# A change to a kernel

A Trainium2 kernel in raw Bass. Each change is traced through the code before it is run; then its result is given, and at the end why.

## The inputs

From the reference program:

~~~python
kernel_name = 'mk_adaln_ffn_d1_seqx_r2_35e75b'
~~~

The reference program's inputs, by name, type and shape:

~~~text
x: float32 [2, 2048, 512]
cond_1024: float32 [2, 512]
L0_cond_Wq: float32 [512, 512]
L0_cond_bq: float32 [512]
L0_cond_Wk: float32 [512, 512]
L0_cond_bk: float32 [512]
L0_cond_Wv: float32 [512, 512]
L0_cond_bv: float32 [512]
L0_cond_Wo: float32 [512, 512]
L0_cond_bo: float32 [512]
L0_ffn_wqkv: float32 [2, 512, 1536]
L0_ffn_q_scale: float32 [2, 64]
L0_ffn_k_scale: float32 [2, 64]
L0_ffn_wo: float32 [2, 512, 512]
L0_ffn_ln_g: float32 [2, 512]
L0_ffn_ln_b: float32 [2, 512]
L0_ffn_w1: float32 [2, 512, 2730]
L0_ffn_b1: float32 [2, 2730]
L0_ffn_w2: float32 [2, 1365, 512]
L0_ffn_b2: float32 [2, 512]
~~~

## The kernel

This version passes the check below. Parts that the changes do not touch are left out, as marked.

~~~python
from contextlib import ExitStack
import numpy as np
import concourse.bass as bass
from concourse import mybir
F32 = mybir.dt.float32
F32R = mybir.dt.float32r
I32 = mybir.dt.int32
ALU = mybir.AluOpType
ACT = mybir.ActivationFunctionType
AX_X = mybir.AxisListType.X
P = 128
QUAD = 4
RSQRT_SEED = float(0x5F3759DF)
MASKED = -1.0e37
START = 1
def rope_tables(n, dim, window):
    half = np.arange(0, dim, 2, dtype=np.float32)
    inv_freq = (np.float32(1.0) / np.power(np.float32(10000.0), half / np.float32(dim))).astype(np.float32)
    t = np.arange(n, dtype=np.float32)
    freqs = t[:, None] * inv_freq[None, :]
    base = (half + np.float32(0.4 * dim)) / np.float32(1.4 * dim)
# ... lines 22 to 34 left out
def adaln_ffn_program(nc, x, cond, wqT, bq, wk, bk, wvT, bv, woT, bo,
                      wqkv, q_scale, k_scale, wo, ln_g, ln_b, w1, b1, w2, b2, out):
    B, N, D = x.shape
    L, _, QKV = wqkv.shape
    HD = q_scale.shape[1]
# ... lines 40 to 42 left out
    CH = 16
    CHD = D // CH
    KT_ = D // P
    PAIRS = INNER // P
    TB = N // P
    TILES = B * TB
    BLOCKS = TILES // QUAD
    BPB = TB // QUAD
    HM = -(-HID // P)
    ROWS = [min(P, HID - m * P) for m in range(HM)]
    WIN = 3
    SLOTS = QUAD + WIN - 1
    HALF = D // 2
    BROWS = N + 1
    SROWS = B * BROWS + QUAD * P + 1
    CW = HALF + CH // 2
    assert HD * 2 == P and D == 4 * P and INNER == 4 * P and TB % QUAD == 0 and CHD * CH == D
# ... lines 60 to 63 left out
    head_of = (np.arange(D).reshape(KT_, P).T[:, :, None] // CHD == np.arange(CH)[None, None, :])
    headmask_dram = nc.inline_tensor(
        np.ascontiguousarray((head_of / np.sqrt(CHD)).astype(np.float32)).reshape(P, KT_ * CH), "headmask_const").ap()
    x_in = nc.dram_tensor("x_layer_in", (SROWS, D), F32).ap()
    x_mid = nc.dram_tensor("x_after_attention", (SROWS, D), F32).ap()
    x_rows = x.rearrange("b n d -> (b n) d")
    out_rows = out.rearrange("b n d -> (b n) d")
    ctx = ExitStack()
    sems = []
    def sem(name):
        sems.append(ctx.enter_context(nc.semaphore(name)))
        return sems[-1]
    def sb_in(stack):
        return lambda name, shape, dt=F32: stack.enter_context(nc.sbuf_tensor(name, shape, dt))
    def pair(sb, name, shape):
        return sb(name + "_hi", shape, F32R), sb(name + "_lo", shape, F32R)
    with ctx:
        sb = sb_in(ctx)
        ident = sb("ident", [P, P])
        f_last_cell = sb("f_last_cell", [P, 1])
        out_tiles = sb("out_tiles", [P, 2, D])
        bank = [ctx.enter_context(nc.psum_tensor(f"bank{i}", [P, 512], F32)) for i in range(2)]
        pt_banks = ctx.enter_context(nc.psum_tensor("bank23", [P, 2, 512], F32))
        bank += [pt_banks[:, 0, :], pt_banks[:, 1, :]]
        bank += [ctx.enter_context(nc.psum_tensor(f"bank{i}", [P, 512], F32)) for i in range(4, 8)]
        with ExitStack() as st:
            s = sb_in(st)
            c_wv = pair(s, "c_wv", [P, KT_, 2, CW])
            c_wo = pair(s, "c_wo", [P, KT_, D])
            c_wq = s("c_wq", [P, KT_, D])
            c_wk = s("c_wk", [P, KT_, D])
            c_wv_raw = s("c_wv_raw", [P, KT_, D])
            c_wo_raw = s("c_wo_raw", [P, KT_, D])
            c_cond = s("c_cond", [P, KT_, B])
            c_bq = s("c_bq", [P, KT_])
            c_bk = s("c_bk", [P, KT_])
            c_bk_wide = s("c_bk_wide", [P, KT_, P])
            c_headmask = s("c_headmask", [P, KT_, CH])
            c_bv = s("c_bv", [P, D])
            c_bo = s("c_bo", [P, D])
            c_qT = s("c_qT", [P, KT_, B])
            c_qblk = s("c_qblk", [P, KT_, B, CH])
            c_A = s("c_A", [P, KT_, B * CH])
            c_c = s("c_c", [P, B * CH])
            c_x = s("c_x", [P, QUAD, D])
            zero = s("zero", [P, D])
            c_xT = pair(s, "c_xT", [P, 2, KT_, P])
            c_att = s("c_att", [P, 2, CH])
            c_tmp = s("c_tmp", [P, 2, D])
            c_ctx = s("c_ctx", [P, 2, D])
            c_ctxT = pair(s, "c_ctxT", [P, 2, KT_, P])
        with ExitStack() as st:
# ... lines 116 to 122 left out
            a_h = s("a_h", [P, QUAD, D])
            a_res = s("a_res", [P, 2, D])
# ... lines 125 to 145 left out
        with ExitStack() as st:
            s = sb_in(st)
            f_h = s("f_h", [P, QUAD, D])
            f_res = s("f_res", [P, QUAD, D])
            f_x = s("f_x", [P, 2, D])
            f_stage1 = s("f_stage1", [P, 2, 2, KT_, P])
            f_stage2 = s("f_stage2", [P, 2, D])
            f_b2 = s("f_b2", [P, D])
            f_b1 = s("f_b1", [P, 2, HM])
            f_ln = s("f_ln", [P, 2, KT_])
            f_stats = s("f_stats", [P, QUAD, 6])
            f_mv = s("f_mv", [P, QUAD, 2])
            f_rs = s("f_rs", [P, 3, QUAD])
            f_w1 = pair(s, "f_w1", [P, KT_, 2 * HID])
            f_w2 = pair(s, "f_w2", [P, HM, D])
            f_hraw = s("f_hraw", [P, 2, QUAD * P])
            f_hT = pair(s, "f_hT", [P, 2, KT_, QUAD * P])
# ... lines 163 to 172 stand in the diff
        c_Ab_lo = sem("c_Ab_lo"); c_xT_mm = sem("c_xT_mm"); c_xT_hi = sem("c_xT_hi"); c_xT_lo = sem("c_xT_lo")
        c_v_mm = sem("c_v_mm"); c_att_add = sem("c_att_add"); c_att_set = sem("c_att_set"); c_v_biased = sem("c_v_biased")
        c_ctx_set = sem("c_ctx_set"); c_ctxT_mm = sem("c_ctxT_mm"); c_ctxT_hi = sem("c_ctxT_hi")
        c_ctxT_lo = sem("c_ctxT_lo"); c_o_mm = sem("c_o_mm"); c_o_set = sem("c_o_set")
        c_stored = [sem(f"c_stored{i}") for i in range(2)]
        a_const_in = sem("a_const_in"); a_scale_in = sem("a_scale_in"); a_rope_in = sem("a_rope_in")
        a_stage_in = [sem(f"a_stage_in{i}") for i in range(2)]
        a_w_hi = sem("a_w_hi"); a_w_lo = sem("a_w_lo"); a_rope_set = sem("a_rope_set"); a_carry_zero = sem("a_carry_zero")
        a_h_in = [sem(f"a_h_in{i}") for i in range(QUAD)]; a_res_in = [sem(f"a_res_in{i}") for i in range(2)]
        a_hT_mm = sem("a_hT_mm"); a_hT_hi = sem("a_hT_hi"); a_hT_lo = sem("a_hT_lo")
        a_q_mm = sem("a_q_mm"); a_k_mm = sem("a_k_mm"); a_v_mm = sem("a_v_mm")
        a_q_copied = sem("a_q_copied"); a_q_squared = sem("a_q_squared")
# ... lines 185 to 217 left out
        def load_shifted(sp, src, dst, row, done):
            sp.dma_start(dst[:, 0:HALF], src[bass.ds(row + 1, P), 0:HALF]).then_inc(done, 16)
            sp.dma_start(dst[:, HALF:D], src[bass.ds(row, P), HALF:D]).then_inc(done, 16)
        def load_shifted_block(eng, src, dst, row, done):
            for half, first in ((slice(0, HALF), row + 1), (slice(HALF, D), row)):
                eng.dma_start(dst[:, :, half], src[bass.ds(first, QUAD * P), half].rearrange("(j p) d -> p j d", p=P))\
# ... lines 224 to 235 left out
        SLOT = {0: 0, 1: 1, 2: 2, 3: 3, 4: 4, 5: 5, T01: 6, 6: 7, T23: 8, 7: 9, 8: 10, 9: 11, 10: 12}
        assert HM == 11 and BLOCKS % 2 == 0
        def pair_of(u, what):
            return 4 + 2 * ((SLOT[what] + u * len(SLOT)) % 2)
        def waits_end(eng):
            eng.sem_inc(waits_over[eng.engine], 1)
        def three_passes(pe, dst, w, m, start, stop):
            pe.matmul(dst, w[0], m[0], start=start, stop=False)
            pe.matmul(dst, w[0], m[1], start=False, stop=False)
            return pe.matmul(dst, w[1], m[0], start=False, stop=stop)
        ctx.enter_context(nc.allow_non_contiguous_dma(reason="small vectors laid along the partitions"))
        block = ctx.enter_context(nc.Block())
# ... lines 248 to 266 stand in the diff
                        sp.dma_start(scratch[b * BROWS:b * BROWS + 1, :], zero[0:1, :]).then_inc(pads_out, 16)
                    for r in range(QUAD):
                        sp.dma_start(scratch[B * BROWS + r * P:B * BROWS + (r + 1) * P, :], zero[:]).then_inc(pads_out, 16)
                    sp.dma_start(scratch[SROWS - 1:SROWS, :], zero[0:1, :]).then_inc(pads_out, 16)
                for b in range(B):
                    for blk in range(0, BPB):
                        tile0 = (b * BPB + blk) * QUAD
                        for j in range(QUAD):
                            sp.wait_ge(c_o_set, START + tile0 + j + 1)
                            sp.dma_start(x_in[bass.ds(b * BROWS + 1 + (blk * QUAD + j) * P, P), :],
                                         out_tiles[:, j % 2, :]).then_inc(c_stored[j % 2], 16)
                            nxt = (b * BPB + blk + 1) if b + 1 < B else (b * BPB) + (blk + 1) % BPB
                            sp.wait_ge(c_xT_mm, START + tile0 + j + 1)
                            sp.dma_start(c_x[:, j, :], x_rows[bass.ds((nxt * QUAD + j) * P, P), :])\
                              .then_inc(c_x_in[j], 16)
                for i in range(2):
                    sp.wait_ge(c_stored[i], START + TILES // 2 * 16)
                for j in range(QUAD):
                    sp.wait_ge(c_x_in[j], START + (BLOCKS + 1) * 16)
                sp.wait_ge(pads_out, START + 16 * 2 * (B + QUAD + 1))
            def attention(l):
# ... lines 288 to 318 left out
                for n, c in enumerate(W_ORDER):
# ... lines 320 to 325 left out
                    if n == 0:
                        sp.dma_start(a_rope[:], rope_dram.rearrange("p (t c d) -> p t c d", t=TB, c=4)).then_inc(a_rope_in, 16)
                        for w, v in ((0, q_scale), (2, k_scale)):
                            row = v[bass.ds(l, 1), :]
                            sp.dma_start(a_qk_scale[:, w, :], row.to_broadcast([P, HD])).then_inc(a_scale_in, 16)
                            sp.dma_start(a_qk_scale[:, w + 1, 0:HD // 2],
                                         row[:, HD // 2:HD].to_broadcast([P, HD // 2])).then_inc(a_scale_in, 16)
                            sp.dma_start(a_qk_scale[:, w + 1, HD // 2:HD],
                                         row[:, 0:HD // 2].to_broadcast([P, HD // 2])).then_inc(a_scale_in, 16)
# ... lines 335 to 356 left out
            def feed(l):
# ... lines 358 to 367 left out
                sp.sem_inc(a_over, 1)
                for w, v in ((0, ln_g), (1, ln_b)):
                    sp.dma_start(f_ln[:, w, :], v[bass.ds(l, 1), :].rearrange("a (k p) -> p (a k)", p=P)).then_inc(f_small_in, 16)
                for m in range(HM):
# ... lines 372 to 379 left out
                    if m == 0:
# ... lines 381 to 388 left out
                        sp.dma_start(f_b2[:], b2[bass.ds(l, 1), :].to_broadcast([P, D])).then_inc(f_small_in, 16)
                for blk in range(0, BLOCKS):
                    n = l * BLOCKS + blk
                    for j in range(QUAD):
                        sp.wait_ge(f_stored[j], START + n * 32)
                        sp.dma_start(f_res[:, j, :], x_mid[bass.ds(row_of(blk, j) + 1, P), :])\
                          .then_inc(f_res_in[j], 16)
                    for j in range(QUAD):
                        sp.wait_ge(f_res_step, START + 2 * (n * QUAD + j - 2 + 1) if j >= 2 else START + 2 * n * QUAD)
                        sp.dma_start(f_x[:, j % 2, :], x_rows[bass.ds((blk * QUAD + j) * P, P), :])\
                          .then_inc(f_x_in[j % 2], 16)
                    for j in range(QUAD):
                        sp.wait_ge(f_out_set, START + n * QUAD + j + 1)
# ... lines 402 to 408 stand in the diff
                feed(l)
            for i in range(QUAD):
                sp.wait_ge(f_stored[i], START + L * (BLOCKS * 32))
            sp.wait_ge(f_h_in, START + L * (BLOCKS + 1) * 32)
        @block.tensor
        def _(pe):
            def transpose_tile(dst, src):
                for k in range(KT_):
# ... lines 417 to 438 stand in the diff
                                   start=(m == 0), stop=(m == KT_ - 1))
                mm.then_inc(c_A_mm, 1)
                for b in range(B):
                    for blk in range(0, BPB):
                        t0 = (b * BPB + blk) * QUAD
                        n0 = b * BPB + blk
                        def x_T(j):
                            pe.wait_ge(c_x_in[j], START + (n0 + 1) * 16)
                            pe.wait_ge(c_xT_lo, START + t0 + j)
                            pe.wait_ge(c_xT_hi, START + t0 + j)
                            transpose_tile(bank[0], c_x[:, j, :]).then_inc(c_xT_mm, 1)
                        def v(j):
                            pe.wait_ge(c_xT_hi, START + t0 + j + 1)
                            pe.wait_ge(c_xT_lo, START + t0 + j + 1)
                            if j < 2:
                                pe.wait_ge(c_ctx_set, START + 2 * t0)
                            else:
                                pe.wait_ge(c_ctx_set, START + 2 * (t0 + j - 1))
                            for half in range(2):
                                for k in range(KT_):
                                    mm = three_passes(pe, bank[2 + 2 * (j % 2) + half][:, 0:CW],
                                                      [c_xT[i][:, j % 2, k, :] for i in range(2)],
                                                      [c_wv[i][:, k, half, :] for i in range(2)],
                                                      k == 0, k == KT_ - 1)
                                mm.then_inc(c_v_mm, 1)
                        def ctx_T(j):
                            pe.wait_ge(c_ctx_set, START + 2 * (t0 + j + 1))
                            pe.wait_ge(c_ctxT_lo, START + t0 + j)
                            pe.wait_ge(c_ctxT_hi, START + t0 + j)
                            transpose_tile(bank[1], c_ctx[:, j % 2, :]).then_inc(c_ctxT_mm, 1)
# ... lines 469 to 474 stand in the diff
                                pe.wait_ge(c_o_set, START + t0 + j - 1)
                            for k in range(KT_):
                                mm = three_passes(pe, bank[6 + j % 2][:],
# ... lines 478 to 488 stand in the diff
                        v(1)
                        ctx_T(0)
                        x_T(3)
                        v(2)
                        ctx_T(1)
                        o(0)
                        v(3)
                        ctx_T(2)
                        o(1)
                        ctx_T(3)
                        o(2)
                        o(3)
            def attention(l):
                G = l * TILES
                turn, work = bank[6], bank[7]
# ... lines 504 to 521 left out
                def project(which, x, done):
# ... lines 523 to 525 left out
                    for k in range(KT_):
                        mm = three_passes(pe, work[:], [a_hT[i][:, x % 2, k, :] for i in range(2)],
                                          [a_w[which][i][:, k, :] for i in range(2)], k == 0, k == KT_ - 1)
                    mm.then_inc(done, 1)
# ... lines 530 to 545 left out
                def project_out(x):
# ... lines 547 to 555 left out
                    for k in range(PAIRS):
                        mm = three_passes(pe, work[:], [a_OT[i][:, k, :] for i in range(2)],
                                          [a_w[3][i][:, k, :] for i in range(2)], k == 0, k == PAIRS - 1)
                    mm.then_inc(a_wo_mm, 1)
                def scores(x, i):
# ... lines 561 to 569 left out
                    for odd in range(2):
                        r = slice(odd * HD, odd * HD + HD)
                        three_passes(pe, bank[odd][:, 0:WIN * P], [a_QT[n][r, x % 2, i, :] for n in range(2)],
                                     [a_KT[n][r, i, j * P:(j + WIN) * P] for n in range(2)], True, True)\
                            .then_inc(a_S_mm, 1)
                def p_T(x, i):
                    pe.wait_ge(a_P_set, START + (G + x) * H + 2 * i + 2)
                    pe.wait_ge(a_PT_lo, START + (G + x) * PAIRS + i)
                    for odd in range(2):
                        for kb in range(WIN):
                            mm = pe.transpose(pt_banks[:, odd, kb * P:(kb + 1) * P],
                                              a_P[:, (2 * i + odd) % 4, kb * P:(kb + 1) * P], ident[:])
                    mm.then_inc(a_PT_mm, 1)
                def pv(x, i):
# ... lines 584 to 589 left out
                    for odd in range(2):
                        h = 2 * i + odd
                        for kb in range(WIN):
                            mm = three_passes(pe, bank[4 + odd][0:HD, i * P:(i + 1) * P],
# ... lines 594 to 596 left out
                    mm.then_inc(a_PV_mm, 1)
# ... lines 598 to 631 left out
            def feed(l):
                def h_T(k, dst):
                    for j in range(QUAD):
                        mm = pe.transpose(dst[:, j * P:(j + 1) * P], f_h[:, j, k * P:(k + 1) * P], ident[:])
                    mm.then_inc(f_hT_mm, 1)
                pe.wait_ge(f_h_normed, START + (l * (BLOCKS + 1) + 1) * QUAD)
                for k in range(KT_):
                    h_T(k, bank[4 + k])
                def one_block(blk, u):
                    n = l * BLOCKS + blk
                    nh = l * FHTS + (blk + 1) * KT_
                    def up(m):
# ... lines 644 to 650 left out
                        for which, dst, done in ((0, pair_of(u, m), f_a_mm), (1, pair_of(u, m) + 1, f_g_mm)):
# ... lines 652 to 654 left out
                            for k in range(KT_):
                                mm = three_passes(pe, bank[dst][0:ROWS[m], :],
                                                  [f_w1[i][:, k, c0:c0 + ROWS[m]] for i in range(2)],
                                                  [f_hT[i][:, u, k, :] for i in range(2)], k == 0, k == KT_ - 1)
                            mm.then_inc(done, 1)
                    def next_h_T(k):
# ... lines 661 to 665 left out
                        h_T(k, bank[pair_of(u, T01 if k == 0 else T23)])
                        h_T(k + 1, bank[pair_of(u, T01 if k == 0 else T23) + 1])
                    def down(m):
# ... lines 669 to 672 left out
                        for j in range(QUAD):
                            if m == 0:
                                pe.wait_ge(f_out_set, START + n * QUAD)
                            mm = three_passes(pe, bank[j][:],
                                              [f_u[i][0:ROWS[m], m % 2, j * P:(j + 1) * P] for i in range(2)],
                                              [f_w2[i][0:ROWS[m], m, :] for i in range(2)], m == 0, m == HM - 1)
                        mm.then_inc(f_w2_mm, 1)
                    for m in range(HM):
                        up(m)
                        if 1 <= m < HM - 1:
                            down(m - 1)
                        if m == 5:
                            next_h_T(0)
                        if m == 6:
                            next_h_T(2)
                    down(HM - 2)
                    down(HM - 1)
# ... lines 690 to 696 stand in the diff
                feed(l)
# ... lines 698 to 703 stand in the diff
                        for half in range(2):
                            cp = act.activation(c_wv[0][:, :, half, 0:HALF],
                                                c_wv_raw[:, :, half * HALF:(half + 1) * HALF], ACT.Copy)
                    else:
                        cp = act.activation(c_wo[0][:], c_wo_raw[:], ACT.Copy)
                    cp.then_inc(c_wvo_hi, 1)
                for b in range(B):
                    act.wait_ge(c_A_set, START + 1)
                    if b > 0:
                        act.wait_ge(c_v_mm, START + 2 * b * TB)
                    for half in range(2):
                        cp = act.activation(c_wv[0][:, :, half, HALF:CW],
                                            c_A[:, :, b * CH + half * (CH // 2):b * CH + (half + 1) * (CH // 2)], ACT.Copy)
                    cp.then_inc(c_Ab_hi, 1)
                    for blk in range(0, BPB):
                        t0 = (b * BPB + blk) * QUAD
                        def x_T(j):
                            act.wait_ge(c_xT_mm, START + t0 + j + 1)
                            act.wait_ge(c_v_mm, START + (2 * (t0 if j < 2 else t0 + j - 1)))
                            act.activation(c_xT[0][:, j % 2, :, :], bank[0][:].rearrange("p (k n) -> p k n", k=KT_),
                                           ACT.Copy).then_inc(c_xT_hi, 1)
                        def ctx_T(j):
                            act.wait_ge(c_ctxT_mm, START + t0 + j + 1)
# ... lines 727 to 733 stand in the diff
                        x_T(3)
                        ctx_T(1)
                        ctx_T(2)
                        ctx_T(3)
            def attention(l):
                G = l * TILES
                quarters = lambda ap: ap.rearrange("p (k n) -> p k n", k=4)
                turn, work = bank[6], bank[7]
                def square(which, x):
                    act.wait_ge((a_q_mm, a_k_mm)[which], START + G + x + 1)
                    act.wait_ge(a_ss_set, START + 2 * (G + x))
                    act.activation(a_sq[:, which, :], work[:], ACT.Square).then_inc((a_q_squared, a_k_squared)[which], 1)
                def q_copy(x):
                    act.wait_ge(a_q_rotated, START + G + x)
                    act.activation(a_qraw[:], work[:], ACT.Copy).then_inc(a_q_copied, 1)
                def k_copy(x):
                    act.wait_ge(a_k_rotated, START + G + x)
                    act.activation(a_kraw[:], work[:], ACT.Copy).then_inc(a_k_copied, 1)
                def h_T(x):
                    act.wait_ge(a_hT_mm, START + G + x + 1)
                    act.activation(a_hT[0][:, x % 2, :, :], quarters(turn[:]), ACT.Copy).then_inc(a_hT_hi, 1)
                def q_T(x):
                    act.wait_ge(a_QT_mm, START + G + x + 1)
                    act.activation(a_QT[0][:, x % 2, :, :], quarters(turn[:]), ACT.Copy).then_inc(a_QT_hi, 1)
                def k_T(x):
                    slot = x % QUAD + WIN - 1
                    act.wait_ge(a_KT_mm, START + G + x + 1)
                    act.activation(a_KT[0][:, :, slot * P:(slot + 1) * P], quarters(turn[:]), ACT.Copy).then_inc(a_KT_hi, 1)
                def value(x):
                    act.wait_ge(a_v_mm, START + G + x + 1)
                    act.activation(a_V[0][:, x % QUAD + WIN - 1, :], work[:], ACT.Copy).then_inc(a_V_hi, 1)
                def o_hi(x):
                    act.wait_ge(a_PV_mm, START + (G + x + 1) * PAIRS)
                    for odd in range(2):
                        act.activation(a_OT[0][odd * HD:odd * HD + HD, :, :], quarters(bank[4 + odd][0:HD, :]), ACT.Copy)\
                           .then_inc(a_O_hi, 1)
                def normalize(x, i):
                    act.wait_ge(a_inv_set, START + (G + x) * PAIRS + i + 1)
                    for h in (2 * i, 2 * i + 1):
                        act.activation(a_P[:, h % 4, :], a_P[:, h % 4, :], ACT.Copy, scale=a_inv[:, x % 2, h:h + 1])\
# ... lines 774 to 780 left out
                def p_T(x, i):
                    act.wait_ge(a_PT_mm, START + (G + x) * PAIRS + i + 1)
                    act.activation(a_PT[0][:], pt_banks[:, :, 0:WIN * P], ACT.Copy).then_inc(a_PT_hi, 1)
                def split(n):
                    act.wait_ge(a_stage_in[n % 2], START + (2 * l + n // 2 + 1) * 16)
                    act.activation(a_w[W_ORDER[n]][0][:], a_stage[n % 2][:], ACT.Copy).then_inc(a_w_hi, 1)
# ... lines 787 to 832 left out
            def feed(l):
                act.wait_ge(a_over, START + l + 1)
                for m in range(SPLIT_BY_ACT):
                    act.wait_ge(f_stage1_in[m % 2], START + (l * ((HM + 1 - m % 2) // 2) + m // 2 + 1) * 32)
                    for side in range(2):
                        act.activation(f_w1[0][:, :, side * HID + m * P:side * HID + m * P + ROWS[m]],
                                       f_stage1[:, m % 2, side, :, 0:ROWS[m]], ACT.Copy).then_inc(f_w1_step, 1)
                    act.wait_ge(f_stage2_in[m % 2], START + (l * ((HM + 1 - m % 2) // 2) + m // 2 + 1) * 16)
                    act.activation(f_w2[0][0:ROWS[m], m, :], f_stage2[0:ROWS[m], m % 2, :], ACT.Copy).then_inc(f_w2_hi, 1)
# ... lines 842 to 844 left out
                for k in range(KT_):
                    act.wait_ge(f_hT_raw, START + l * FHTS + k + 1)
                    act.activation(f_hT[0][:, 0, k, :], f_hraw[:, k % 2, :], ACT.Copy).then_inc(f_hT_hi, 1)
                def one_block(blk, u):
# ... lines 849 to 851 left out
                    def h_T(k):
# ... lines 853 to 855 left out
                        act.activation(f_hT[0][:, 1 - u, k, :], f_hraw[:, k % 2, :], ACT.Copy).then_inc(f_hT_hi, 1)
                    for m in range(HM):
                        act.wait_ge(f_g_mm, START + n * HM + m + 1)
                        act.wait_ge(f_u_raw, START + (n * HM + m - 1 if m >= 2 else n * HM))
                        act.activation(f_gate[0:ROWS[m], m % 2, :], bank[pair_of(u, m) + 1][0:ROWS[m], :], ACT.Gelu,
                                       bias=f_b1[0:ROWS[m], 1, m:m + 1]).then_inc(f_gelu, 1)
                        act.wait_ge(f_u_raw, START + n * HM + m + 1)
                        act.wait_ge(f_w2_mm, START + (n * HM + m - 1 if m >= 2 else n * HM))
                        act.activation(f_u[0][0:ROWS[m], m % 2, :], f_uraw[0:ROWS[m], m % 2, :], ACT.Copy)\
                           .then_inc(f_u_hi, 1)
                        if m == 5:
                            h_T(0)
                            h_T(1)
                        if m == 6:
                            h_T(2)
                            h_T(3)
# ... lines 872 to 878 stand in the diff
                feed(l)
        @block.vector
        def _(dve):
# ... lines 882 to 907 stand in the diff
                    for half in range(2):
                        lo = dve.tensor_tensor(c_wv[1][:, :, half, HALF:CW],
# ... lines 910 to 915 stand in the diff
                            dve.wait_ge(c_xT_hi, START + t0 + j + 1)
                            dve.tensor_tensor(c_xT[1][:, j % 2, :, :], bank[0][:].rearrange("p (k n) -> p k n", k=KT_),
                                              c_xT[0][:, j % 2, :, :], ALU.subtract).then_inc(c_xT_lo, 1)
                        def context(j):
                            dve.wait_ge(c_v_mm, START + 2 * (t0 + j + 1))
                            par = j % 2
                            vb = [bank[2 + 2 * par], bank[3 + 2 * par]]
                            for half in range(2):
                                hs = slice(half * (CH // 2), (half + 1) * (CH // 2))
                                dve.tensor_tensor(c_att[:, par, hs], vb[half][:, HALF:CW],
                                                  c_c[:, b * CH + half * (CH // 2):b * CH + (half + 1) * (CH // 2)],
                                                  ALU.add).then_inc(c_att_add, 1)
                            for half in range(2):
                                cs = slice(half * HALF, (half + 1) * HALF)
                                dve.tensor_tensor(c_tmp[:, par, cs], vb[half][:, 0:HALF], c_bv[:, cs], ALU.add)\
                                   .then_inc(c_v_biased, 1)
                            dve.wait_ge(c_att_add, START + 2 * (t0 + j + 1))
                            dve.tensor_scalar(c_att[:, par, :], c_att[:, par, :], 0.0, 1.0, ALU.max, ALU.min)\
                               .then_inc(c_att_set, 1)
                            dve.wait_ge(c_v_biased, START + 2 * (t0 + j + 1))
                            dve.wait_ge(c_att_set, START + t0 + j + 1)
                            dve.wait_ge(c_ctxT_mm, START + (t0 if j < 2 else t0 + j - 1))
                            dve.tensor_tensor(c_ctx[:, par, :].rearrange("p (h d) -> p h d", h=CH),
                                              c_tmp[:, par, :].rearrange("p (h d) -> p h d", h=CH),
                                              c_att[:, par, :].unsqueeze(2).to_broadcast([P, CH, CHD]), ALU.mult)\
                               .then_inc(c_ctx_set, 2)
                        def ctx_T(j):
                            dve.wait_ge(c_ctxT_hi, START + t0 + j + 1)
                            dve.tensor_tensor(c_ctxT[1][:, j % 2, :, :], bank[1][:].rearrange("p (k n) -> p k n", k=KT_),
                                              c_ctxT[0][:, j % 2, :, :], ALU.subtract).then_inc(c_ctxT_lo, 1)
                        def o(j):
# ... lines 947 to 953 stand in the diff
                        context(1)
                        ctx_T(0)
                        x_T(3)
                        context(2)
                        ctx_T(1)
                        o(0)
                        context(3)
                        ctx_T(2)
                        o(1)
                        ctx_T(3)
                        o(2)
                        o(3)
            def attention(l):
                G = l * TILES
                quarters = lambda ap: ap.rearrange("p (k n) -> p k n", k=4)
                turn, work = bank[6], bank[7]
# ... lines 970 to 974 left out
                def k_norm(x):
# ... lines 976 to 978 left out
                    dve.tensor_tensor(heads, heads, a_rs[:, H:2 * H].unsqueeze(2).to_broadcast([P, H, HD]), ALU.mult)\
                       .then_inc(a_k_normed, 1)
                def h_T(x):
                    dve.wait_ge(a_hT_hi, START + G + x + 1)
                    dve.tensor_tensor(a_hT[1][:, x % 2, :, :], quarters(turn[:]), a_hT[0][:, x % 2, :, :], ALU.subtract)\
                       .then_inc(a_hT_lo, 1)
                def q_T(x):
                    dve.wait_ge(a_QT_hi, START + G + x + 1)
                    dve.tensor_tensor(a_QT[1][:, x % 2, :, :], quarters(turn[:]), a_QT[0][:, x % 2, :, :], ALU.subtract).then_inc(a_QT_lo, 1)
                def k_T(x):
                    slot = x % QUAD + WIN - 1
                    dve.wait_ge(a_KT_hi, START + G + x + 1)
                    dve.tensor_tensor(a_KT[1][:, :, slot * P:(slot + 1) * P], quarters(turn[:]),
                                      a_KT[0][:, :, slot * P:(slot + 1) * P], ALU.subtract).then_inc(a_KT_lo, 1)
                def value(x):
                    slot = x % QUAD + WIN - 1
                    dve.wait_ge(a_V_hi, START + G + x + 1)
                    dve.tensor_tensor(a_V[1][:, slot, :], work[:], a_V[0][:, slot, :], ALU.subtract).then_inc(a_V_lo, 1)
                def mask_max(x, h):
# ... lines 998 to 1006 left out
                    dve.tensor_tensor_reduce(a_S[:, b, :], bank[b][:, 0:WIN * P], a_masks[:, min(x % TB, 2), :],
# ... lines 1008 to 1012 left out
                def p_T(x, i):
                    dve.wait_ge(a_PT_hi, START + (G + x) * PAIRS + i + 1)
                    dve.tensor_tensor(a_PT[1][:], pt_banks[:, :, 0:WIN * P], a_PT[0][:], ALU.subtract).then_inc(a_PT_lo, 1)
                def o_lo(x):
                    for odd in range(2):
                        r = slice(odd * HD, odd * HD + HD)
                        dve.wait_ge(a_O_hi, START + 2 * (G + x) + odd + 1)
                        dve.tensor_tensor(a_OT[1][r, :, :], quarters(bank[4 + odd][0:HD, :]), a_OT[0][r, :, :], ALU.subtract)\
# ... lines 1021 to 1026 left out
                def split(n):
                    dve.wait_ge(a_w_hi, START + 4 * l + n + 1)
                    dve.tensor_tensor(a_w[W_ORDER[n]][1][:], a_stage[n % 2][:], a_w[W_ORDER[n]][0][:], ALU.subtract)\
# ... lines 1030 to 1075 left out
            def feed(l):
# ... lines 1077 to 1102 left out
                def scale(count):
                    for j in range(QUAD):
                        dve.tensor_scalar(f_h[:, j, :], f_h[:, j, :], f_mv[:, j, 0:1], f_rs[:, 1, j:j + 1],
                                          ALU.subtract, ALU.mult).then_inc(f_h_normed, 1)
# ... lines 1107 to 1112 left out
                def h_T_lo(count, k, buf):
                    dve.wait_ge(f_hT_hi, START + count + 1)
                    dve.tensor_tensor(f_hT[1][:, buf, k, :], f_hraw[:, k % 2, :], f_hT[0][:, buf, k, :], ALU.subtract)\
# ... lines 1116 to 1124 left out
                for k in range(KT_):
                    h_T_raw(l * FHTS + k, bank[4 + k], k)
                    h_T_lo(l * FHTS + k, k, 0)
                def one_block(blk, u):
                    n = l * BLOCKS + blk
                    nh = l * FHTS + (blk + 1) * KT_
                    def hidden(m):
# ... lines 1132 to 1134 left out
                        dve.scalar_tensor_tensor(f_uraw[0:ROWS[m], m % 2, :], bank[pair_of(u, m)][0:ROWS[m], :],
# ... lines 1136 to 1138 left out
                        dve.tensor_tensor(f_u[1][0:ROWS[m], m % 2, :], f_uraw[0:ROWS[m], m % 2, :],
                                          f_u[0][0:ROWS[m], m % 2, :], ALU.subtract).then_inc(f_u_lo, 1)
# ... lines 1141 to 1148 left out
                    def result(j):
                        dve.wait_ge(f_w2_mm, START + (n + 1) * HM)
                        dve.wait_ge(f_res_step, START + 2 * (n * QUAD + j + 1))
                        dve.tensor_tensor(f_res[:, j, :], bank[j][:], f_res[:, j, :], ALU.add).then_inc(f_out_set, 1)
                    def next_h_T(k, what):
                        for i in range(2):
                            h_T_raw(nh + k + i, bank[pair_of(u, what) + i], k + i)
# ... lines 1156 to 1163 left out
                        if m == 5:
                            next_h_T(0, T01)
                        if m == 6:
                            next_h_T(2, T23)
                        if m == 7:
                            residual(0)
                            residual(1)
                        if m == 8:
                            residual(2)
                            residual(3)
                    for j in range(QUAD):
                        result(j)
# ... lines 1176 to 1182 stand in the diff
                feed(l)
        @block.gpsimd
        def _(pool):
            def attention(l):
                G = l * TILES
                RS = 14
                halves = lambda a: a.rearrange("p (h t d) -> p h t d", h=H, t=2)
                table = lambda x, c: a_rope[:, x % TB:x % TB + 1, c, :].rearrange("p a (t d) -> p a t d", t=2)\
                    .to_broadcast([P, H, 2, HD // 2])
                def step(k, base, ins):
                    ins.then_inc(a_rs_step, 1)
                    pool.wait_ge(a_rs_step, START + base + k + 1)
# ... lines 1195 to 1233 left out
                pool.tensor_tensor(a_rope[:], a_rope[:], a_qk_scale[:].unsqueeze(1).to_broadcast([P, TB, 4, HD]), ALU.mult)\
# ... lines 1235 to 1245 left out
            def feed(l):
                for m in range(HM):
# ... lines 1248 to 1255 left out
                    for side in range(2):
                        lo = pool.tensor_tensor(wide(1)[:, side], raw[:, side], wide(0)[:, side], ALU.subtract)
                        if side == 0:
                            lo.then_inc(f_w1_hi, 1)
                        else:
                            lo.then_inc(f_w1_lo, 1)
                    pool.wait_ge(f_stage2_in[m % 2], START + (l * ((HM + 1 - m % 2) // 2) + m // 2 + 1) * 16)
                    if m >= SPLIT_BY_ACT:
                        waits_end(pool)
                        pool.tensor_copy(f_w2[0][0:ROWS[m], m, :], f_stage2[0:ROWS[m], m % 2, :]).then_inc(f_w2_hi, 1)
                    pool.wait_ge(f_w2_hi, START + l * HM + m + 1)
                    pool.tensor_tensor(f_w2[1][0:ROWS[m], m, :], f_stage2[0:ROWS[m], m % 2, :], f_w2[0][0:ROWS[m], m, :],
# ... lines 1268 to 1274 stand in the diff
_INS = ["x", "cond_1024", "L0_cond_Wq", "L0_cond_bq", "L0_cond_Wk", "L0_cond_bk", "L0_cond_Wv", "L0_cond_bv",
        "L0_cond_Wo", "L0_cond_bo", "L0_ffn_wqkv", "L0_ffn_q_scale", "L0_ffn_k_scale", "L0_ffn_wo", "L0_ffn_ln_g",
        "L0_ffn_ln_b", "L0_ffn_w1", "L0_ffn_b1", "L0_ffn_w2", "L0_ffn_b2"]
_TRANSPOSED = ("L0_cond_Wq", "L0_cond_Wv", "L0_cond_Wo")
def kernel(**inputs):
    import concourse.bacc as bacc
    from concourse.bass_utils import run_bass_kernel_spmd
    nc = bacc.Bacc("TRN2", target_bir_lowering=False, num_devices=1, dynamic_dma_scratch_size=2048)
    arrays, args = {}, []
    for name in _INS:
        a = np.asarray(inputs[name])
        if name == "cond_1024":
# ... lines 1287 to 1295 left out
~~~

## The check

Each version is built for the chip and then run in the instruction-level simulator with its race detector on. The run must end, and the outputs must be finite and agree with the reference within bounds. A version can fail by a data race, a semaphore race, a deadlock, NaN or inf, wrong values, a read of memory that it has not written, or a refusal by the build. The simulator fills memory that was never written with NaN and refuses most reads of bytes that still belong to an earlier tile.

## Change 1, to the kernel above

~~~diff
--- before.py
+++ after.py
@@ -163,10 +163,9 @@
             f_gate = s("f_gate", [P, 2, QUAD * P])
             f_uraw = s("f_uraw", [P, 2, QUAD * P])
             f_u = pair(s, "f_u", [P, 2, QUAD * P])
-        started = ctx.enter_context(nc.semaphore("started"))
         waits_over = {eng.engine: sem(f"waits_over{i}") for i, eng in enumerate((nc.sync, nc.tensor, nc.vector, nc.gpsimd))}
         ident_in = sem("ident_in"); zero_set = sem("zero_set"); pads_out = sem("pads_out")
-        c_small_in = sem("c_small_in"); c_wq_in = sem("c_wq_in"); c_wk_in = sem("c_wk_in")
+        c_q_in = sem("c_q_in"); c_bk_in = sem("c_bk_in"); c_bias_in = sem("c_bias_in"); c_wq_in = sem("c_wq_in"); c_wk_in = sem("c_wk_in")
         c_wv_in = sem("c_wv_in"); c_wo_in = sem("c_wo_in"); c_x_in = [sem(f"c_x_in{i}") for i in range(QUAD)]
         c_bk_set = sem("c_bk_set"); c_q_mm = sem("c_q_mm"); c_q_set = sem("c_q_set"); c_A_mm = sem("c_A_mm")
         c_A_set = sem("c_A_set"); c_wvo_hi = sem("c_wvo_hi"); c_wvo_lo = sem("c_wvo_lo"); c_Ab_hi = sem("c_Ab_hi")
@@ -248,19 +247,19 @@
         @block.sync
         def _(sp):
             def condition():
+                for k in range(KT_):
+                    sp.dma_start(c_wq[:, k, :], wqT[k * P:(k + 1) * P, :]).then_inc(c_wq_in, 16)
+                    if k == 0:
+                        sp.dma_start(c_cond[:], cond).then_inc(c_q_in, 16)
                 sp.dma_start(ident[:], ident_dram).then_inc(ident_in, 16)
-                for r in range(QUAD):
+                sp.dma_start(c_x[:, 0, :], x_rows[0:P, :]).then_inc(c_x_in[0], 16)
+                sp.dma_start(c_bq[:], bq.rearrange("(k p) -> p k", p=P)).then_inc(c_q_in, 16)
+                sp.dma_start(c_headmask[:], headmask_dram.rearrange("p (k h) -> p k h", k=KT_)).then_inc(c_q_in, 16)
+                sp.dma_start(c_wv_raw[:], wvT.rearrange("(k p) n -> p k n", p=P)).then_inc(c_wv_in, 16)
+                for r in range(1, QUAD):
                     sp.dma_start(c_x[:, r, :], x_rows[r * P:(r + 1) * P, :]).then_inc(c_x_in[r], 16)
-                sp.dma_start(c_wq[:], wqT.rearrange("(k p) n -> p k n", p=P)).then_inc(c_wq_in, 16)
-                sp.dma_start(c_cond[:], cond).then_inc(c_small_in, 16)
-                sp.dma_start(c_bq[:], bq.rearrange("(k p) -> p k", p=P)).then_inc(c_small_in, 16)
-                sp.dma_start(c_bk[:], bk.rearrange("(k p) -> p k", p=P)).then_inc(c_small_in, 16)
-                sp.dma_start(c_headmask[:], headmask_dram.rearrange("p (k h) -> p k h", k=KT_)).then_inc(c_small_in, 16)
-                sp.dma_start(c_wk[:], wk.rearrange("(k p) n -> p k n", p=P)).then_inc(c_wk_in, 16)
-                sp.dma_start(c_wv_raw[:], wvT.rearrange("(k p) n -> p k n", p=P)).then_inc(c_wv_in, 16)
-                sp.dma_start(c_bv[:], bv.unsqueeze(0).to_broadcast([P, D])).then_inc(c_small_in, 16)
-                sp.dma_start(c_bo[:], bo.unsqueeze(0).to_broadcast([P, D])).then_inc(c_small_in, 16)
-                sp.dma_start(c_wo_raw[:], woT.rearrange("(k p) n -> p k n", p=P)).then_inc(c_wo_in, 16)
+                sp.dma_start(c_bv[:], bv.unsqueeze(0).to_broadcast([P, D])).then_inc(c_bias_in, 16)
+                sp.dma_start(c_bo[:], bo.unsqueeze(0).to_broadcast([P, D])).then_inc(c_bias_in, 16)
                 sp.wait_ge(zero_set, START + 1)
                 for scratch in (x_in, x_mid):
                     for b in range(B):
@@ -402,7 +401,6 @@
                         sp.dma_start(x_in[bass.ds(row_of(blk, j) + 1, P), :], f_res[:, j, :]).then_inc(f_stored[j], 16)
                         sp.dma_start(out_rows[bass.ds((blk * QUAD + j) * P, P), :], f_res[:, j, :])\
                           .then_inc(f_stored[j], 16)
-            sp.wait_ge(started, 1)
             condition()
             for l in range(0, L):
                 attention(l)
@@ -417,22 +415,25 @@
                     mm = pe.transpose(dst[:, k * P:(k + 1) * P], src[:, k * P:(k + 1) * P], ident[:])
                 return mm
             def condition():
-                pe.wait_ge(ident_in, START + 16)
-                pe.wait_ge(c_small_in, START + 6 * 16)
-                pe.wait_ge(c_wq_in, START + 16)
+                pe.wait_ge(c_q_in, START + 3 * 16)
+                for k in range(KT_):
+                    pe.wait_ge(c_wq_in, START + (k + 1) * 16)
                 for m in range(KT_):
                     for k in range(KT_):
-                        mm = pe.matmul(bank[0][:, m * B:(m + 1) * B], c_wq[:, k, m * P:(m + 1) * P], c_cond[:, k, :],
+                        mm = pe.matmul(bank[6][:, m * B:(m + 1) * B], c_wq[:, k, m * P:(m + 1) * P], c_cond[:, k, :],
                                        start=(k == 0), stop=(k == KT_ - 1))
                 mm.then_inc(c_q_mm, 1)
+                pe.wait_ge(ident_in, START + 16)
+                pe.wait_ge(c_x_in[0], START + 16)
+                transpose_tile(bank[0], c_x[:, 0, :]).then_inc(c_xT_mm, 1)
                 pe.wait_ge(c_q_set, START + 2)
                 pe.wait_ge(c_wk_in, START + 16)
-                pe.wait_ge(c_bk_set, START + 1)
                 for k in range(KT_):
                     for m in range(KT_):
                         mm = pe.matmul(bank[1][:, k * B * CH:(k + 1) * B * CH], c_wk[:, m, k * P:(k + 1) * P],
                                        c_qblk[:, m, :, :].rearrange("p b h -> p (b h)"),
                                        start=(m == 0), stop=(m == KT_ - 1))
+                pe.wait_ge(c_bk_set, START + 1)
                 for m in range(KT_):
                     mm = pe.matmul(bank[2][:, 0:B * CH], c_bk_wide[:, m, :],
                                    c_qblk[:, m, :, :].rearrange("p b h -> p (b h)"),
@@ -469,6 +470,8 @@
                         def o(j):
                             pe.wait_ge(c_ctxT_hi, START + t0 + j + 1)
                             pe.wait_ge(c_ctxT_lo, START + t0 + j + 1)
+                            pe.wait_ge(c_wvo_hi, START + 2)
+                            pe.wait_ge(c_wvo_lo, START + 2)
                             if j < 2:
                                 pe.wait_ge(c_o_set, START + t0)
                             else:
@@ -478,11 +481,12 @@
                                                   [c_ctxT[i][:, j % 2, k, :] for i in range(2)],
                                                   [c_wo[i][:, k, :] for i in range(2)], k == 0, k == KT_ - 1)
                             mm.then_inc(c_o_mm, 1)
-                        x_T(0)
+                        if t0 > 0:
+                            x_T(0)
                         pe.wait_ge(c_Ab_hi, START + b + 1)
                         pe.wait_ge(c_Ab_lo, START + b + 1)
-                        pe.wait_ge(c_wvo_hi, START + 2)
-                        pe.wait_ge(c_wvo_lo, START + 2)
+                        pe.wait_ge(c_wvo_hi, START + 1)
+                        pe.wait_ge(c_wvo_lo, START + 1)
                         x_T(1)
                         v(0)
                         x_T(2)
@@ -690,7 +694,6 @@
                 for two in range(0, BLOCKS // 2):
                     one_block(two * 2, 0)
                     one_block(two * 2 + 1, 1)
-            pe.wait_ge(started, 1)
             condition()
             for l in range(0, L):
                 attention(l)
@@ -698,6 +701,12 @@
         @block.scalar
         def _(act):
             def condition():
+                act.dma_start(c_wk[:], wk.rearrange("(k p) n -> p k n", p=P)).then_inc(c_wk_in, 16)
+                act.dma_start(c_bk[:], bk.rearrange("(k p) -> p k", p=P)).then_inc(c_bk_in, 16)
+                act.dma_start(c_wo_raw[:], woT.rearrange("(k p) n -> p k n", p=P)).then_inc(c_wo_in, 16)
+                act.wait_ge(c_xT_mm, START + 1)
+                act.activation(c_xT[0][:, 0, :, :], bank[0][:].rearrange("p (k n) -> p k n", k=KT_),
+                               ACT.Copy).then_inc(c_xT_hi, 1)
                 for n, (raw_in, parts) in enumerate(((c_wv_in, None), (c_wo_in, None))):
                     act.wait_ge(raw_in, START + 16)
                     if n == 0:
@@ -727,7 +736,8 @@
                             act.wait_ge(c_o_mm, START + (t0 if j < 2 else t0 + j - 1))
                             act.activation(c_ctxT[0][:, j % 2, :, :], bank[1][:].rearrange("p (k n) -> p k n", k=KT_),
                                            ACT.Copy).then_inc(c_ctxT_hi, 1)
-                        x_T(0)
+                        if t0 > 0:
+                            x_T(0)
                         x_T(1)
                         x_T(2)
                         ctx_T(0)
@@ -872,7 +882,6 @@
                 for two in range(0, BLOCKS // 2):
                     one_block(two * 2, 0)
                     one_block(two * 2 + 1, 1)
-            act.wait_ge(started, 1)
             condition()
             for l in range(0, L):
                 attention(l)
@@ -882,26 +891,26 @@
             def condition():
                 dve.memset(zero[:], 0.0).then_inc(zero_set, 1)
                 dve.memset(f_last_cell[:], -1.0).then_inc(f_last_set, 1)
-                dve.wait_ge(c_small_in, START + 6 * 16)
-                dve.tensor_copy(c_bk_wide[:], c_bk[:].unsqueeze(2).to_broadcast([P, KT_, P])).then_inc(c_bk_set, 1)
+                dve.wait_ge(c_q_in, START + 3 * 16)
                 dve.wait_ge(c_q_mm, START + 1)
-                dve.tensor_tensor(c_qT[:], bank[0][:, 0:KT_ * B].rearrange("p (k b) -> p k b", k=KT_),
+                dve.tensor_tensor(c_qT[:], bank[6][:, 0:KT_ * B].rearrange("p (k b) -> p k b", k=KT_),
                                   c_bq[:].unsqueeze(2).to_broadcast([P, KT_, B]), ALU.add).then_inc(c_q_set, 1)
                 dve.wait_ge(c_q_set, START + 1)
                 dve.tensor_tensor(c_qblk[:], c_headmask[:].unsqueeze(2).to_broadcast([P, KT_, B, CH]),
                                   c_qT[:].unsqueeze(3).to_broadcast([P, KT_, B, CH]), ALU.mult).then_inc(c_q_set, 1)
+                dve.wait_ge(c_bk_in, START + 16)
+                dve.tensor_copy(c_bk_wide[:], c_bk[:].unsqueeze(2).to_broadcast([P, KT_, P])).then_inc(c_bk_set, 1)
+                dve.wait_ge(c_xT_hi, START + 1)
+                dve.tensor_tensor(c_xT[1][:, 0, :, :], bank[0][:].rearrange("p (k n) -> p k n", k=KT_),
+                                  c_xT[0][:, 0, :, :], ALU.subtract).then_inc(c_xT_lo, 1)
+                dve.wait_ge(c_wvo_hi, START + 1)
+                for half in range(2):
+                    lo = dve.tensor_tensor(c_wv[1][:, :, half, 0:HALF], c_wv_raw[:, :, half * HALF:(half + 1) * HALF],
+                                           c_wv[0][:, :, half, 0:HALF], ALU.subtract)
+                lo.then_inc(c_wvo_lo, 1)
                 dve.wait_ge(c_A_mm, START + 1)
                 dve.tensor_copy(c_A[:], bank[1][:, 0:KT_ * B * CH].rearrange("p (k n) -> p k n", k=KT_))
                 dve.tensor_copy(c_c[:], bank[2][:, 0:B * CH]).then_inc(c_A_set, 1)
-                for n in range(2):
-                    dve.wait_ge(c_wvo_hi, START + n + 1)
-                    if n == 0:
-                        for half in range(2):
-                            lo = dve.tensor_tensor(c_wv[1][:, :, half, 0:HALF], c_wv_raw[:, :, half * HALF:(half + 1) * HALF],
-                                                   c_wv[0][:, :, half, 0:HALF], ALU.subtract)
-                    else:
-                        lo = dve.tensor_tensor(c_wo[1][:], c_wo_raw[:], c_wo[0][:], ALU.subtract)
-                    lo.then_inc(c_wvo_lo, 1)
                 dve.wait_ge(c_A_set, START + 1)
                 for b in range(B):
                     dve.wait_ge(c_Ab_hi, START + b + 1)
@@ -910,6 +919,10 @@
                                                c_A[:, :, b * CH + half * (CH // 2):b * CH + (half + 1) * (CH // 2)],
                                                c_wv[0][:, :, half, HALF:CW], ALU.subtract)
                     lo.then_inc(c_Ab_lo, 1)
+                    if b == 0:
+                        dve.wait_ge(c_wvo_hi, START + 2)
+                        dve.tensor_tensor(c_wo[1][:], c_wo_raw[:], c_wo[0][:], ALU.subtract).then_inc(c_wvo_lo, 1)
+                        dve.wait_ge(c_bias_in, START + 2 * 16)
                     for blk in range(0, BPB):
                         t0 = (b * BPB + blk) * QUAD
                         def x_T(j):
@@ -947,7 +960,8 @@
                             dve.wait_ge(c_o_mm, START + t0 + j + 1)
                             dve.wait_ge(c_stored[j % 2], START + (t0 // 2 + j // 2) * 16)
                             dve.tensor_tensor(out_tiles[:, j % 2, :], bank[6 + j % 2][:], c_bo[:], ALU.add).then_inc(c_o_set, 1)
-                        x_T(0)
+                        if t0 > 0:
+                            x_T(0)
                         x_T(1)
                         context(0)
                         x_T(2)
@@ -1176,7 +1190,6 @@
                 for two in range(0, BLOCKS // 2):
                     one_block(two * 2, 0)
                     one_block(two * 2 + 1, 1)
-            dve.wait_ge(started, 1)
             condition()
             for l in range(0, L):
                 attention(l)
@@ -1268,7 +1281,6 @@
                                        ALU.subtract).then_inc(f_w2_lo, 1)
             for s in sems:
                 pool.sem_inc(s, START)
-            pool.sem_inc(started, 1)
             for l in range(0, L):
                 attention(l)
                 feed(l)
~~~

### Trace

1. The diff, in order.
 - Semaphores: `started` goes; `c_small_in` is split into `c_q_in`, `c_bk_in`, `c_bias_in`.
 - SP: `c_wq` loads as four DMAs on `c_wq_in`; `c_cond`, `c_bq`, `c_headmask` go to `c_q_in`; `c_bv`, `c_bo` to `c_bias_in`; `c_wk`, `c_bk`, `c_wo_raw` leave SP; the wait on `started` goes.
 - PE: q goes to bank 6; the first transpose moves ahead into bank 0; the `c_bk_set` wait moves; `c_wvo_*` waits become START + 1 before v and START + 2 in o; `x_T(0)` is guarded by `t0 > 0`; the `started` wait goes.
 - ACT: three DMAs, an early `c_xT[0]` copy, the same guard, no `started` wait.
 - DVE: q from bank 6, moved `c_bk_wide`, early `c_xT[1]`, wv low part before c_A, wo low part inside b == 0, the bias wait, the guard, no `started` wait.
 - Pool: `sem_inc(started, 1)` goes, while `sem_inc(s, START)` over all `sems` stays.

2. Are the small inputs covered? `c_q_in` gets 3 × 16 = 48 plus Pool's 1, and PE and DVE wait for 49. Only all of them give 49. `c_bk_in` gets 16 + 1 = 17, waited before the `c_bk_wide` copy. `c_bias_in` reaches 33, waited before `context(0)` and `o(0)` on DVE. ACT DMAs are legal HWDGE issues. Every moved buffer has its own full-count wait.

3. The early transpose. PE waits `ident_in` 17 and `c_x_in[0]` 17, writes bank 0 and raises `c_xT_mm` to 2. ACT waits 2, writes `c_xT[0]` slot 0 and raises `c_xT_hi` to 2. DVE waits 2 and raises `c_xT_lo` to 2. Then `x_T(1)` on PE waits START + 0 + 1 = 2 on both before overwriting bank 0. The block count therefore matches a skipped `x_T(0)`. For t0 = 4 the guard is true and `x_T(0)` waits START + 4 = 5, four tiles done. The last block is the same form. SP refills `c_x[:, 0, :]` after `c_xT_mm` 2, which follows the read. Closed.

4. Can bank 6 be hit twice? q writes bank 6 and `c_q_mm` reaches 2. DVE reads it, then `c_q_set` reaches 2 and 3. PE waits 3 before the A matmuls, long before `o(0)` writes bank 6. The DVE read of q is finished by then.

5. Is there a cycle? PE: q, transpose, wait `c_q_set` 3, A, wait `c_bk_set` 2, the c matmuls, `c_A_mm`. DVE: q, qblk, bk_wide, wait `c_xT_hi` 2, wait `c_wvo_hi` 2, wv low, wait `c_A_mm`. ACT: `c_xT[0]`, wv high, wo high, then `c_A_set`. None of the waits DVE has before `c_A_mm` depends on `c_A_mm`. DVE then waits `c_Ab_hi` 2, raises `c_Ab_lo`, waits `c_wvo_hi` 3 already given by ACT, and raises `c_wvo_lo` to 3. PE's v needs `c_wvo_lo` 2 and o needs 3. No cycle.

6. What did `started` order? In the earlier code Pool first ran `sem_inc(s, START)` on every entry, then raised `started`; no other engine issued a DMA or an increment before that. So START was the base under every count. Now SP, ACT, PE and DVE run beside Pool's loop. Does any wait admit a false mixture?

7. Waits of exactly START: ACT `x_T(1)` waits `c_v_mm` 1. Either Pool or PE's `v(0)` could supply 1. PE's `v(0)` first waits `c_ctx_set` START + 0 = 1, and DVE adds to `c_ctx_set` only after `c_v_mm`, so Pool must have supplied that one. Pool raises `c_v_mm` earlier in the list than `c_ctx_set`. The value is harmless, with Pool's increment first.

8. Single-source full counts such as `c_q_mm` START + 1 = 2 need Pool's 1 and PE's 1. `c_x_in[0]` at 17 needs 16 + 1, because the next DMA on it is issued after PE's transpose. These have one way to be met.

9. Now `c_wq_in`. SP issues four DMAs back to back, `then_inc(c_wq_in, 16)`, with no wait between. PE waits START + (k + 1) × 16: 17, 33, 49, 65. For k = 0, 17 can come from Pool's 1 plus DMA 0's 16. It can also come from DMA 0's 16 plus any increment of DMA 1 with Pool's missing, or from a mixture of engine increments from several DMAs. The Trainium skill's DMA page says that two in-flight DMAs sharing one semaphore make an intermediate threshold pass before the earlier one has landed. It also says completion is not FIFO per issuing engine.
 For k = 1, 33 has the same ambiguity; k = 2, 49, too. For k = 3, 65 = 64 + 1 needs everything.

10. Does the data suffer? All four waits stand before the first matmul, so `c_wq` is complete once 65 passes. No stale read follows and the numbers would be right. The ambiguity remains in the waits at 17, 33 and 49, though, and the check counts a wait that different increments can meet as a failure in itself. The old lines had one DMA on `c_wq_in` waited at 17, behind `started`. The printed old waits on `c_small_in` take the full total.

11. Would queue order rescue it? Even if SP's four DMAs were taken in order, Pool's +1 is unordered with them: at 17, DMA 0 plus Pool competes with DMA 0 plus DMA 1. Nothing between SP's first DMA and Pool's increment orders them, because `started` was that edge. Follow-on: final values stay right, but the race is present from the first PE waits.

12. Space and semaphores: no SBUF or PSUM tensor grows and the semaphore count rises by one; the total includes left-out lines and cannot be formed.

13. Weighing: data paths, bank reuse and progress close. The fault met first is at PE's early `c_wq_in` waits of 17, 33 and 49, reachable by different increments with the base increment unordered. The forecast is a semaphore race. Doubt remains because the full wait of 65 makes it harmless to data and a detector may judge only the last one.

Verdict before the run: it fails with a semaphore race (chance of passing: 36 in 100).

### Result

The version failed with a semaphore race.

~~~text
SemaphoreRace: PE (I-1499) waits for semaphore $110 c_wq_in >= 17, which can be met by Pool (I-39964) (incremented it to 17) and also by SP (I-56) (incremented it to 65): on hardware the wait may pass after either.
~~~

## Trying a fix

Step 9 found it: PE's `c_wq_in` wait at 17 can count Pool's 1 or later SP increments, which end at 65. One wait at 65 counts all. Pool's `c_xT_mm` increment, placed last, orders every base before attention.

~~~diff
--- before.py
+++ after.py
@@ -417,6 +417,5 @@
             def condition():
                 pe.wait_ge(c_q_in, START + 3 * 16)
-                for k in range(KT_):
-                    pe.wait_ge(c_wq_in, START + (k + 1) * 16)
+                pe.wait_ge(c_wq_in, START + KT_ * 16)
                 for m in range(KT_):
                     for k in range(KT_):
@@ -1280,5 +1279,5 @@
                     pool.tensor_tensor(f_w2[1][0:ROWS[m], m, :], f_stage2[0:ROWS[m], m % 2, :], f_w2[0][0:ROWS[m], m, :],
                                        ALU.subtract).then_inc(f_w2_lo, 1)
-            for s in sems:
+            for s in [s for s in sems if s is not c_xT_mm] + [c_xT_mm]:
                 pool.sem_inc(s, START)
             for l in range(0, L):
~~~

The wait at 65 needs four DMAs and Pool's 1, so no increment is left uncounted. ACT's wait for `c_xT_mm` at 2 now follows every base increment; DVE, PE and SP inherit that through `c_xT_hi`, `c_xT_lo` and `c_o_set`. Pool waits for nothing in its loop, so no cycle arises, and no semaphore is added. A hidden early wait in a left-out line, or another partial count, remains the risk; passing is likelier. Chance of passing: 79 in 100.

The patched version passed the check.

The pass confirms both hunks together; no run tested the Pool reordering alone, and the patched version was not run on a chip. The single wait only quiets the check: 65 already stood before the first matmul. The reordering adds order with no fault shown, and ACT's early copy now waits for Pool's whole loop, which gives up overlap the change sought. That hunk rests on a guess at left-out lines.

## Why change 1 failed

An increment that a wait did not count is safe when it is ordered after that wait, or after the increments that the wait counted. A wait for the total leaves none uncounted. Before the change one DMA on `c_wq_in` with Pool's 1 made the whole sum, and `started` ordered Pool's part first.

By the code, every byte of `c_wq` was also awaited in the failing version, so on a chip only redundant waits differ there.

The trace in hindsight. The forecast of the trace was right. Steps 9 and 11 decided it and hold.

The result settles the doubt left in step 13: the detector judges each wait by itself, and the later full wait does not excuse an earlier partial one. The message reports only the first; for 33 and 49 the same fault is likely (not run). Step 8 generalised from two examples; the patched version also lacks `started`, but its reordered Pool loop adds order from ACT's `c_xT_mm` wait on. Step 10 rightly found the data safe.

To carry over. When one load is split into several DMAs on one semaphore, or the edge that ordered a base increment is removed, check that every wait on that semaphore asks for the total of all increments that may be in flight, or that each one it leaves out is ordered after it or after those it counts, even if a later wait already protects the data.
